# A change to a kernel

A Trainium2 kernel in Tile for eight cores. Each change is traced through the code before it is run; then its result is given, and at the end why.

## The inputs

From the reference program:

~~~python
kernel_name = 'mk_xattn_ffn_d1_seqx_r2_27e98e'
~~~

The reference program's inputs, by name, type and shape, before any split over the cores:

~~~text
x: bfloat16 [1, 4096, 512]
ctx_1024: bfloat16 [1, 3202, 512]
L0_xattn_Wq: bfloat16 [512, 512]
L0_xattn_bq: bfloat16 [512]
L0_xattn_Wk: bfloat16 [512, 512]
L0_xattn_bk: bfloat16 [512]
L0_xattn_Wv: bfloat16 [512, 512]
L0_xattn_bv: bfloat16 [512]
L0_xattn_Wo: bfloat16 [512, 512]
L0_xattn_bo: bfloat16 [512]
L0_ffn_W_experts: bfloat16 [8, 512, 512]
L0_ffn_b_experts: bfloat16 [8, 512]
L0_ffn_W_router: bfloat16 [8, 512]
L0_ffn_b_router: bfloat16 [8]
~~~

## The kernel

This version passes the check below. Parts that the changes do not touch are left out, as marked.

~~~python
import numpy as np
import concourse.bass as bass
from concourse import mybir
BF = mybir.dt.bfloat16
F32 = mybir.dt.float32
AF = mybir.ActivationFunctionType
OP = mybir.AluOpType
PSUM = bass.MemoryType.PSUM
D = 512
NK = 4
H = 16
E = 32
HG = 4
S = 3202
SH = 384
REP = S - 8 * SH
NX = REP - 128
SQ = SH // 2
NB = 4
SCALE = 1.0 / float(np.sqrt(E))
EPS = 1e-5
NEXP = 8
GROUP = 3
LAG = 2
FIRST = 6
NEAR = 1
PER = 4.7
TURNS = 37
START = 2.25
DENSE = 1500
FILL = 512
SAFE = 60.0
QMAX, KMAX = 19.0, 25.0
WARM = 9
def input_shard_spec():
    return {
        "x": (None, ("core_a", "core_b", "hbm"), None),
        "L0_ffn_W_experts": (("core_a", "core_b", "hbm"), None, None),
    }
def _consts():
    ident = np.eye(128, dtype=np.float32)
    m2 = np.zeros((128, HG, H), np.float32)
    for p in range(128):
        for g in range(HG):
            m2[p, g, 4 * g + p // 32] = 1.0
    c1 = np.concatenate([ident, m2.reshape(128, 64)], axis=1)
    vm = np.zeros((32, 512), np.float32)
    for r in range(32):
        vm[r, 32 * (r // 2):32 * (r // 2) + 32] = 1.0
    return c1, vm
def kernel(tc, ins, outs):
# ... lines 52 to 55 left out
    ET = mybir.EngineType
    AX = mybir.AxisListType.X
    c1_np, vm_np = _consts()
    with tc.tile_pool(name="cst", bufs=1) as cst, \
            tc.tile_pool(name="big", bufs=1) as big, \
            tc.tile_pool(name="pp", bufs=10) as pp, \
            tc.tile_pool(name="wk", bufs=2) as wk:
        xq = big.tile([128, 4, D], BF, name="xq")
# ... lines 64 to 66 left out
        c1f = cst.tile([128, 192], BF, name="c1f")
        nc.gpsimd.dma_start(out=c1f[:], in_=nc.inline_tensor(c1_np, name="c1tab")[:])
        ident = c1f[:, 0:128]
        xo = big.tile([128, 4, D], BF, name="xo")
# ... lines 71 to 73 left out
        xe = big.tile([NX, D], BF, name="xe")
        nc.scalar.dma_start(out=xe[:], in_=ctx[0, 8 * SH + 128:S, :])
        wk_t = cst.tile([128, NK, D], BF, name="wk_t")
        nc.sync.dma_start(out=wk_t[:], in_=ins["L0_xattn_Wk"].rearrange("(k p) o -> p k o", p=128))
        bk_r = cst.tile([1, D], BF, name="bk_r")
        nc.gpsimd.dma_start(out=bk_r[:], in_=ins["L0_xattn_bk"].rearrange("(a o) -> a o", a=1))
        bq16 = cst.tile([16, 4, E], BF, name="bq16")
        nc.gpsimd.dma_start(out=bq16[:], in_=ins["L0_xattn_bq"].rearrange("(h a e) -> h a e", a=1, e=E).to_broadcast([16, 4, E]))
        wk_own = cst.tile([128, NK, 2 * E], BF, name="wk_own")
        nc.sync.dma_start(out=wk_own[:], in_=ins["L0_xattn_Wk"].rearrange("(k p) o -> p k o", p=128)[:, :, bass.ds(pid * (2 * E), 2 * E)])
        bk_own = cst.tile([1, 2 * E], BF, name="bk_own")
        nc.sync.dma_start(out=bk_own[:], in_=ins["L0_xattn_bk"][bass.ds(pid * (2 * E), 2 * E)].rearrange("(a o) -> a o", a=1))
        wq_t = cst.tile([128, NK, D], BF, name="wq_t")
        nc.sync.dma_start(out=wq_t[:], in_=ins["L0_xattn_Wq"].rearrange("(k p) o -> p k o", p=128))
        rept = cst.tile([64, 2, 4, E], BF, name="rept")
        wv_t = cst.tile([128, NK, D], BF, name="wv_t")
        nc.sync.dma_start(out=wv_t[:], in_=ins["L0_xattn_Wv"].rearrange("(k p) o -> p k o", p=128))
        bvb = cst.tile([128, D], BF, name="bvb")
        nc.gpsimd.dma_start(out=bvb[:], in_=ins["L0_xattn_bv"].rearrange("(a o) -> a o", a=1).to_broadcast([128, D]))
        wv_own = cst.tile([128, NK, 2 * E], BF, name="wv_own")
        nc.sync.dma_start(out=wv_own[:], in_=ins["L0_xattn_Wv"].rearrange("(k p) o -> p k o", p=128)[:, :, bass.ds(pid * (2 * E), 2 * E)])
        bv_own = cst.tile([128, 2 * E], BF, name="bv_own")
        nc.sync.dma_start(out=bv_own[:], in_=ins["L0_xattn_bv"][bass.ds(pid * (2 * E), 2 * E)].rearrange("(a o) -> a o", a=1).to_broadcast([128, 2 * E]))
        vmask = cst.tile([32, D], BF, name="vmask")
        nc.gpsimd.dma_start(out=vmask[:], in_=nc.inline_tensor(vm_np, name="vmtab")[:])
        wraw = big.tile([128, NK, D], BF, name="wraw")
        xb = big.tile([128, NB, D], BF, name="xb")
        wo_t = cst.tile([128, NK, D], BF, name="wo_t")
        bo_r = cst.tile([1, D], BF, name="bo_r")
        wr = cst.tile([8, D], BF, name="wr")
        br_r = cst.tile([1, NEXP], BF, name="br_r")
        be_t = cst.tile([8, D], BF, name="be_t")
        def late_loads():
            for dst, corner, src in (
                (wraw[:], wraw[0:1, 0, 0:1], ins["L0_ffn_W_experts"][0].rearrange("(t p) i -> p t i", p=128)),
                (wr[:], wr[0:1, 0:1], ins["L0_ffn_W_router"][:, :]),
                (xb[:], xb[0:1, 0, 0:1], x[0].rearrange("(t p) d -> p t d", p=128)),
                (wo_t[:], wo_t[0:1, 0, 0:1], ins["L0_xattn_Wo"].rearrange("(k p) o -> p k o", p=128)),
                (bo_r[:], bo_r[0:1, 0:1], ins["L0_xattn_bo"].rearrange("(a o) -> a o", a=1)),
                (br_r[:], br_r[0:1, 0:1], ins["L0_ffn_b_router"].rearrange("(a o) -> a o", a=1)),
                (be_t[:], be_t[0:1, 0:1], ins["L0_ffn_b_experts"][:, :]),
            ):
                nc.vector.memset(corner, 0.0)
                nc.sync.dma_start(out=dst, in_=src)
        zw = cst.tile([128, 512], BF, name="zw")
        nc.vector.memset(zw[:], 0.0)
        neghalf = cst.tile([128, 4], F32, name="neghalf")
        nc.vector.memset(neghalf[:], -0.5)
        ones32 = cst.tile([128, 32], BF, name="ones32")
        nc.vector.memset(ones32[:], 1.0)
        ones_w = cst.tile([1, SH], BF, name="ones_w")
        nc.vector.memset(ones_w[:], 1.0)
        ones_r = ones_w[:, 0:128]
        limits = cst.tile([1, 2], F32, name="limits")
        nc.vector.memset(limits[:, 0:1], QMAX ** 2)
        nc.vector.memset(limits[:, 1:2], KMAX ** 2)
        KR = [big.tile([64, 8, SQ], BF, name=f"KR{h}") for h in range(2)]
        VA = [big.tile([128, 8, 3, E], BF, name=f"VA{h}") for h in range(2)]
        QR = [big.tile([128, 8, 4, 32], BF, name=f"QR{h}") for h in range(2)]
        WA = big.tile([128, 8, NK, D], BF, name="WA")
        YA = [nc.dram_tensor(f"ya{b}", [8, 128, D], BF) for b in range(NB - 1)]
        YA += [big.tile([128, 8, D // 2], BF, name=f"YA3{h}") for h in range(2)]
        k_own = [big.tile([64, 8, SQ], BF, name=f"k_own{h}") for h in range(2)]
        v_own = [big.tile([128, 3, 8 * E], BF, name=f"v_own{h}") for h in range(2)]
        VX = big.tile([128, 2 * E], BF, name="VX")
        VE = big.tile([32, 2 * E], BF, name="VE")
        q_own = [big.tile([128, 8, 128], BF, name=f"q_own{h}") for h in range(2)]
        wt_own = big.tile([128, NK, D], BF, name="wt_own")
        cT = big.tile([128, NK, SH + REP], BF, name="cT")
        KT = big.tile([128, 2, 25 * 128], BF, name="KT")
        kbd = big.tile([128, 2, HG, 32], BF, name="kbd")
        vbd = big.tile([32, 2, D], BF, name="vbd")
        pex = big.tile([32, NB, 128], BF, name="pex")
        cex = big.tile([128, NK, 32], BF, name="cex")
        xT = big.tile([128, NK, 4, 128], BF, name="xT")
        wrT = cst.tile([128, NK, NEXP], BF, name="wrT")
        bqf = cst.tile([128, H], F32, name="bqf")
# ... lines 151 to 153 left out
        blocks = cst.tile([128, 4, 32], BF, name="blocks")
        qm = cst.tile([128, 4, 32], BF, name="qm")
        ql_max = cst.tile([128, 1], F32, name="ql_max")
        QF = [big.tile([128, 8, 4, 32], BF, name=f"QF{h}") for h in range(2)]
        far = cst.tile([128, 4], BF, name="far")
        unsafe = cst.tile([1, 32], BF, name="unsafe")
        everyone = cst.tile([1, 8, 32], BF, name="everyone")
        redo = cst.tile([1, 1], mybir.dt.int32, name="redo")
        YX = nc.dram_tensor("yx", [8, 128, NB * D], BF)
# ... lines 163 to 166 left out
        ) as cc, tc.manual_schedule(engines={ET.PE, ET.Activation, ET.DVE}):
            def share(dst, src, sem, **pat):
                inc = cc.remote_dma_broadcast_einops(dst, src, remote_sem=cc.sems[sem], **pat)
                cc.wait_inc(cc.sems[sem], inc, acquire=[dst])
            def copy(eng, dst, src):
                if eng == 0:
                    nc.scalar.activation(dst, src, AF.Copy)
                else:
                    nc.vector.tensor_copy(dst, src)
            def k_pair(hh, c, kp):
                for k in range(NK + 1):
                    for u in range(4):
                        col = (2 * (c + u // 2) + hh) * E
                        nc.tensor.matmul(
                            kp[32 * u:32 * u + 32, :],
                            lhsT=wk_t[:, k, col:col + E] if k < NK else bk_r[:, col:col + E],
                            rhs=cT[:, k, (u % 2) * SQ:(u % 2 + 1) * SQ] if k < NK else ones_w[:, 0:SQ], start=(k == 0), stop=(k == NK))
            def k_own_copy(hh, c, kp, engs):
                for d in range(2):
                    copy(engs[d], k_own[hh][:, c + d:c + 4:2, :], kp[64 * d:64 * d + 64, :, :])
            def k_replicated(hh, alloc, eng):
# ... lines 188 to 195 left out
                kex = wk.tile([128, NX], BF, name="kex")
# ... lines 197 to 202 left out
            def v_replicated(alloc):
                vp = alloc([128, 2, 2 * E])
                kinds = ((VX, 128, cT[:, :, SH:SH + 128]), (VE, 32, cex[:]))
                for j, (dst, rows, src) in enumerate(kinds):
                    for k in range(NK):
                        nc.tensor.matmul(vp[0:rows, j, :], lhsT=src[:, k, :], rhs=wv_own[:, k, :], start=(k == 0), stop=(k == NK - 1))
                for j, (dst, rows, src) in enumerate(kinds):
                    nc.vector.tensor_tensor(dst[:], vp[0:rows, j, :], bv_own[0:rows, :], OP.add)
            def q_heads(hh, c0, n, alloc):
                qp = alloc([128, n, 128])
                for c in range(c0, c0 + n):
                    h = 2 * c + hh
                    for k in range(NK):
                        for i in range(4):
                            nc.tensor.matmul(qp[32 * i:32 * i + 32, c - c0, :], lhsT=wq_t[:, k, h * E:(h + 1) * E], rhs=xT[:, k, i, :], start=(k == 0), stop=(k == NK - 1))
                bias = bqf[:].rearrange("p (c h) -> p h c", h=2)[:, hh, c0:c0 + n]
                nc.vector.tensor_tensor(q_own[hh][:, c0:c0 + n, :], qp[:], bias.unsqueeze(2).to_broadcast([128, n, 128]), OP.add)
            def v_tile(hh, t, alloc):
                vp = alloc([128, 8 * E])
                for k in range(NK):
                    nc.tensor.matmul(
                        vp[:].rearrange("p (c e) -> p c e", e=E),
                        lhsT=cT[:, k, t * 128:(t + 1) * 128],
                        rhs=wv_t[:, k, :].rearrange("p (c h e) -> p h c e", h=2, e=E)[:, hh], start=(k == 0), stop=(k == NK - 1))
                nc.vector.tensor_tensor(
                    v_own[hh][:, t, :].rearrange("p (c e) -> p c e", e=E), vp[:].rearrange("p (c e) -> p c e", e=E),
                    bvb[:].rearrange("p (c h e) -> p h c e", h=2, e=E)[:, hh], OP.add)
            def share_k(hh):
                share(KR[hh][:], k_own[hh][:], 4 * hh, rearrange="R p S f -> S p R f")
            def share_q(hh):
                share(QR[hh][:].rearrange("p r g q -> p r (g q)"), q_own[hh][:], 4 * hh + 1, rearrange="R p S f -> S p R f")
            def share_v(hh):
                share(VA[hh][:], v_own[hh][:], 4 * hh + 2, rearrange="R p t (S f) -> S p R t f")
            def query(rows, b, g, src):
                return src[b // 2][rows, 4 * (b % 2):4 * (b % 2) + 4, g, :]
            def replicate(hh, r, alloc, eng):
                kp = alloc([128, SH])
                for u in range(2):
                    nc.tensor.matmul(kp[:, u * SQ:(u + 1) * SQ], lhsT=rept[:, u].rearrange("p i e -> p (i e)"), rhs=KR[hh][:, r, :], start=True, stop=True)
                copy(eng, KT[:, hh, r * SH:(r + 1) * SH], kp[:])
            def spread_v(hh):
                nc.vector.tensor_tensor(
                    vbd[:, hh].rearrange("p (j d) -> p j d", d=E),
                    VE[:, hh * E:(hh + 1) * E].unsqueeze(1).to_broadcast([32, H, E]),
                    vmask[:].rearrange("p (j d) -> p j d", d=E), OP.mult)
            def square_keys(hh, square):
                nc.gpsimd.memset(xsq, 0.0)
                square(ksq, KR[hh][:].rearrange("p r s -> p (r s)"))
                for n, rest in ((0, KT[0:32, hh, 8 * SH:8 * SH + 128]), (128, kbd[0:32, hh, 0, :])):
                    square(xsq[:, n:n + rest.shape[1]], rest)
            def square_pool(dst, src):
                nc.gpsimd.tensor_tensor(dst, src, src, OP.mult)
            def square_act(dst, src):
                nc.scalar.activation(dst, src, AF.Square)
            def square_queries(hh):
                square_pool(qsq, QR[hh][:].rearrange("p r g q -> p (r g q)"))
            head = c1f[:, 128:132]
            def far_keys(hh, t):
                for c in range(12):
                    nc.tensor.matmul(t[:, 2 * c:2 * c + 2], lhsT=ksq[:, c * 128:(c + 1) * 128], rhs=head[0:64, 0:2], start=True, stop=True)
                for c in range(2):
                    nc.tensor.matmul(t[:, 24 + c:25 + c], lhsT=xsq[:, c * 128:(c + 1) * 128], rhs=head[0:32, 0:1], start=True, stop=True)
                nc.vector.tensor_reduce(far[:, 2 * hh + 1:2 * hh + 2], t[:, 0:26], AX, OP.max)
            def far_queries(hh, t):
                for c in range(8):
                    nc.tensor.matmul(t[:, 4 * c:4 * c + 4], lhsT=qsq[:, c * 128:(c + 1) * 128], rhs=head, start=True, stop=True)
                nc.vector.tensor_reduce(far[:, 2 * hh:2 * hh + 1], t[:, 0:32], AX, OP.max)
            def farthest(col, n, t):
                for j in range(n):
                    nc.tensor.matmul(t[:, j, :], lhsT=far[:, col + j:col + j + 1], rhs=ident, start=True, stop=True)
                sq = wk.tile([1, 2], F32, name="sq")
                nc.vector.tensor_reduce(sq[:, 0:n], t[:, 0:n, :], AX, OP.max)
                return sq
            def set_queries(hh, okb, t):
                nc.tensor.matmul(t[:], lhsT=ones_r, rhs=okb[:], start=True, stop=True)
                okc = wk.tile([128, 1], F32, name="okc")
                nc.vector.tensor_copy(okc[:], t[:])
                nc.vector.tensor_scalar(QF[hh][:], QR[hh][:], okc[:], None, OP.mult)
            def bound_test(hh, t):
                sq = farthest(2 * hh, 2, t)
                ok = wk.tile([1, 4], F32, name="ok")
                nc.vector.tensor_tensor(ok[:, 0:2], sq[:], limits[:], OP.is_le)
                nc.vector.tensor_tensor(ok[:, 2:3], sq[:, 0:1], sq[:, 1:2], OP.mult)
                nc.vector.scalar_tensor_tensor(ok[:, 3:4], ok[:, 2:3], (SAFE / SCALE) ** 2, ok[:, 0:1], OP.is_le, OP.mult)
                okb = wk.tile([1, 1], BF, name="okb")
                nc.vector.tensor_tensor(okb[:], ok[:, 3:4], ok[:, 1:2], OP.mult)
                nc.vector.tensor_scalar(unsafe[:, hh:hh + 1], okb[:], -1.0, 1.0, OP.mult, OP.add)
                return okb
            with tc.tile_pool(name="ps0", bufs=1, space=PSUM) as ps0:
                spots = [0]
                def alloc0(shape, dt=F32):
                    spots[0] += 1
                    return ps0.tile(shape, dt, name=f"ps{(spots[0] - 1) % 6}")
                scr = wk.tile([128, 1], F32, name="scr")
                nc.scalar.activation(scr[:], neghalf[:, 0:1], AF.Exp)
                wps = ps0.tile([128, 512], F32, name="kpa1")
                for i in range(WARM):
                    nc.tensor.matmul(wps[:], lhsT=zw[:, 0:128], rhs=zw[:], start=True, stop=True)
                def transpose_rows(src, rows, dst, eng):
                    tp = alloc0([128, NK, 128], BF)
                    for k in range(NK):
                        nc.tensor.transpose(tp[:, k, 0:rows], src[:, k * 128:(k + 1) * 128], ident[0:rows, 0:rows])
                    copy(eng, dst, tp[:, :, 0:rows])
                st4 = wk.tile([128, 4, 6], F32, name="st4", bufs=1)
# ... lines 307 to 315 left out
                mv4 = wk.tile([128, 4, 2], F32, name="mv4", bufs=1)
                for i in range(4):
                    nc.vector.bn_aggr(mv4[:, i, :], st4[:, i, :])
                ve4 = wk.tile([128, 4], F32, name="ve4", bufs=1)
                nc.vector.tensor_scalar(ve4[:], mv4[:, :, 1], EPS, None, OP.add)
                rs4 = wk.tile([128, 4], F32, name="rs4", bufs=1)
# ... lines 322 to 327 left out
                kpa = [ps0.tile([128, 2, SQ], F32, name=f"kpa{h}", bufs=1) for h in range(2)]
# ... lines 329 to 347 left out
                for r in range(8):
                    if r == 3:
                        far_keys(0, ps0.tile([128, 64], F32, name="kpa0"))
                    if r == 5:
                        sq = farthest(1, 1, ps0.tile([1, 2, 128], F32, name="kpa1"))
                    replicate(0, r, lambda shape: ps0.tile(shape, F32, name=spot[r]), int(r in (1, 3)))
                okk = wk.tile([1, 1], BF, name="okk", bufs=1)
                nc.vector.tensor_tensor(okk[:], sq[:, 0:1], limits[:, 1:2], OP.is_le)
                kpm = ps0.tile([128, 1], F32, name="kpa0")
                nc.tensor.matmul(kpm[:], lhsT=ones_r, rhs=okk[:], start=True, stop=True)
                first = query(slice(0, 128), 0, 0, QR)
                fsq = wk.tile([128, 4, 32], BF, name="fsq", bufs=1)
                nc.vector.tensor_tensor(fsq[:], first, first, OP.mult)
                ql = ps0.tile([128, 128], F32, name="ps2")
# ... lines 362 to 364 left out
                v_tile(0, 0, lambda shape: ps0.tile(shape, F32, name="ps5"))
            with tc.tile_pool(name="psr", bufs=1, space=PSUM, reuse_waits="tile") as psr:
                def misc(shape, dt=F32):
                    if state["last bank"]:
                        return state["last bank"](shape, dt)
                    return psr.tile(shape, dt, name=f"bank{(state['pair'] + 1) % 2}")
                quartets = []
                for b in range(NB):
                    for pair in range(2):
                        for gl in range(2):
                            for q in range(6):
                                quartets.append((b, pair, (gl, q)))
                        if pair == 0:
                            quartets.append((b, None, None))
                units = [(m, i) for m in range(len(quartets)) for i in range(4)]
                groups = [units[k:k + GROUP] for k in range(0, len(units), GROUP)]
                acc = {}
                state = {"pair": -1, "last": -1, "n": -1, "open": False, "last bank": None, "busy": -9, "hold": -1}
                miscq = []
                def later(delay, fn, length=1, wait=0, light=False):
                    miscq.append((delay, fn, length, state["n"] + wait, light))
                def value(kt, hh):
                    return VA[hh][:, kt // 3, kt % 3, :] if kt < 24 else VX[:, hh * E:(hh + 1) * E]
                def part(m, c):
                    b, pair, pay = quartets[m]
                    if pair is None:
                        return 24, c
                    return 4 * pay[1] + c, 2 * pair + pay[0]
                def emit_extra(hh):
                    t = misc([32, 2, 128])
                    for bb in range(2):
                        for g in range(HG):
                            nc.tensor.matmul(t[:, bb, :], lhsT=kbd[:, hh, g, :], rhs=query(slice(0, 128), 2 * hh + bb, g, QF), start=(bb == 0 and g == 0), stop=(g == HG - 1), skip_group_check=True)
                    nc.scalar.activation(pex[:, 2 * hh:2 * hh + 2, :], t[:], AF.Exp, scale=SCALE)
                def emit_scores(n, us, idle):
                    s = psr.tile([128, GROUP, 512], F32, name="s", bufs=2)
                    if idle:
                        for j in range(0, idle, 512):
                            f = min(512, idle - j)
                            nc.tensor.matmul(s[:, j // 512, 0:f], lhsT=zw[:, 0:128], rhs=zw[:, 0:f], start=True, stop=True)
                    for c in range(4):
                        for j, (m, i) in enumerate(us):
                            rows = slice(32 * i, 32 * i + 32)
                            b = quartets[m][0]
                            kt, g = part(m, c)
                            nc.tensor.matmul(s[:, j, c * 128:(c + 1) * 128], lhsT=KT[rows, b // 2, kt * 128:(kt + 1) * 128], rhs=qm[rows, :, :] if b == g == 0 else query(rows, b, g, QF), start=True, stop=True)
                    p = pp.tile([128, GROUP, 512], BF, name="p")
                    k = len(us)
                    nc.scalar.activation(p[:, 0:k, :], s[:, 0:k, :], AF.Exp, scale=SCALE)
                    ph = pp.tile([128, GROUP, 256], BF, name="ph", bufs=9)
                    for j, u in enumerate(us):
                        where[u] = (p, ph, j)
                    return lambda eng: eng.tensor_tensor(ph[:, 0:k, :], p[:, 0:k, 0:256], p[:, 0:k, 256:512], OP.add)
                where = {}
                def start_pair(b, pair):
                    while state["open"]:
                        miscq.pop(0)[1]()
                    state["pair"] += 1
                    a = psr.tile([128, 2, 2, 128], F32, name=f"bank{state['pair'] % 2}")
                    acc[(b, pair)] = a
                    for gl in range(2):
                        g = 2 * pair + gl
                        nc.tensor.matmul(a[:, 0, gl, :], lhsT=vbd[:, b // 2, g * 128:(g + 1) * 128], rhs=pex[:, b, :], start=(gl == 0), stop=False, skip_group_check=True)
                        nc.tensor.matmul(a[:, 1, gl, :], lhsT=vmask[:, g * 128:(g + 1) * 128], rhs=pex[:, b, :], start=False, stop=False, skip_group_check=True)
                def emit_pv(m, pair, part_of=None):
                    b = quartets[m][0]
                    a = acc[(b, pair)]
                    whole = quartets[m][1] is None
                    for which in ([part_of] if whole else [0]):
                        for c in (range(2 * pair, 2 * pair + 2) if whole else range(2 * part_of, 2 * part_of + 2)):
                            kt, g = part(m, c)
                            for i in range(4):
                                p, _, j = where[(m, i)]
                                nc.tensor.matmul(a[32 * i:32 * i + 32, which, g - 2 * pair, :], lhsT=ones32[:] if which else value(kt, b // 2), rhs=p[:, j, c * 128:(c + 1) * 128], start=False, stop=False, skip_group_check=True)
                def emit_sum(m, c):
                    b, pair, pay = quartets[m]
                    a = acc[(b, pair)]
                    if True:
                        for i in range(4):
                            _, ph, j = where[(m, i)]
                            nc.tensor.matmul(a[32 * i:32 * i + 32, 1, pay[0], :], lhsT=ones32[:], rhs=ph[:, j, c * 128:(c + 1) * 128], start=False, stop=(pay == (1, 5) and c == 1), skip_group_check=True)
                attnT = {}
                def finish_pair(b, pair, now=False):
                    a = acc.pop((b, pair))
                    if pair == 0:
                        attnT[b] = wk.tile([128, HG, 128], BF, name="attnT")
                    rc = wk.tile([128, 2, 128], F32, name="rc", bufs=1)
                    if now:
                        src = a
                    else:
                        src = wk.tile([128, 2, 2, 128], F32, name="ac", bufs=1)
                        nc.vector.tensor_copy(src[:], a[:])
                    def divide(gl):
                        nc.vector.reciprocal(rc[:, gl, :], src[:, 1, gl, :])
                        nc.vector.tensor_tensor(attnT[b][:, 2 * pair + gl, :], src[:, 0, gl, :], rc[:, gl, :], OP.mult)
                    for gl in range(2):
                        if now:
                            divide(gl)
                        else:
                            spread.append((True, lambda gl=gl: divide(gl)))
                spread = []
                def wo_matmuls(b, o, ks, last):
                    for k in ks:
                        nc.tensor.matmul(o, lhsT=attnT[b][:, k, :], rhs=wo_t[:, k, :], start=(k == 0), stop=(k == last))
                def gate_logits(x2, t):
                    for k in range(NK):
                        nc.tensor.matmul(t[:], lhsT=x2[:, k, :], rhs=wrT[:, k, :], start=(k == 0), stop=False)
                    nc.tensor.matmul(t[:], lhsT=ones_r, rhs=br_r[:], start=False, stop=True)
                    lg = wk.tile([128, NEXP], F32, name="lg")
                    nc.vector.tensor_copy(lg[:], t[:])
                    m8 = wk.tile([128, 8], F32, name="m8")
                    nc.vector.max(m8[:], lg[:])
                    nm = wk.tile([128, 1], F32, name="nm")
                    nc.vector.tensor_scalar(nm[:], m8[:, 0:1], -1.0, None, OP.mult)
                    return lg, m8, nm
                def gate_weights(lg, m8, nm):
                    ex = wk.tile([128, NEXP], F32, name="ex")
                    sm = wk.tile([128, 1], F32, name="sm")
                    nc.scalar.activation(ex[:], lg[:], AF.Exp, bias=nm[:], accum_out=sm[:])
                    rsm = wk.tile([128, 1], F32, name="rsm")
                    nc.vector.reciprocal(rsm[:], sm[:])
                    wm = wk.tile([128, NEXP], F32, name="wm")
                    nc.vector.scalar_tensor_tensor(wm[:], lg[:], m8[:, 1:2], ex[:], OP.is_ge, OP.mult)
                    w = wk.tile([128, NEXP], F32, name="w")
                    nc.vector.tensor_scalar(w[:], wm[:], rsm[:], None, OP.mult)
                    wb = wk.tile([128, NEXP], BF, name="wbb")
                    nc.vector.tensor_copy(wb[:], w[:])
                    return w, wb
                def transposed(xn, t):
                    for k in range(NK):
                        nc.tensor.transpose(t[:, k, :], xn[:, k * 128:(k + 1) * 128], ident)
                    x2 = wk.tile([128, NK, 128], BF, name="x2")
                    nc.vector.tensor_copy(x2[:], t[:])
                    return x2
                def transposed_weights(wb, t):
                    nc.tensor.transpose(t[:], wb[:], ident)
                    wT = wk.tile([8, 128], BF, name="wT")
                    nc.vector.tensor_copy(wT[:], t[:])
                    return wT
                sel = wq_t[0:8, 2:4, :].rearrange("p a (b q) -> p (a b) q", q=128)
                turn = [0]
                def spread_weights(wT, e0, t):
                    for j in range(4):
                        nc.tensor.matmul(t[:, j, :], lhsT=sel[:, e0 + j, :], rhs=wT[:], start=True, stop=True)
                def scaled_rows(x2, wB):
                    t = wk_t[:, turn[0] % 4, :].rearrange("p (k q) -> p k q", k=NK)
                    turn[0] += 1
                    nc.vector.tensor_tensor(t, x2[:], wB.unsqueeze(1).to_broadcast([128, NK, 128]), OP.mult)
                    return t
                def layernorm(src, dst):
                    st = wk.tile([128, 6], F32, name="st")
                    nc.vector.bn_stats(st[:], src)
                    mv = wk.tile([128, 2], F32, name="mv")
                    nc.vector.bn_aggr(mv[:], st[:])
                    ve = wk.tile([128, 1], F32, name="ve")
                    nc.vector.tensor_scalar(ve[:], mv[:, 1:2], EPS, None, OP.add)
                    rs = wk.tile([128, 1], F32, name="rs")
                    nc.gpsimd.tensor_tensor(rs[:], ve[:], neghalf[:, 0:1], OP.pow)
                    return lambda: nc.vector.tensor_scalar(dst, src, mv[:, 0:1], rs[:], OP.subtract, OP.mult)
                def bound_all():
                    nc.vector.tensor_reduce(redo[:], everyone[:].rearrange("p r f -> p (r f)"), AX, OP.max)
                def ffn_stages(b):
                    st = {}
                    def wo(ks):
                        def f():
                            if ks[0] == 0:
                                st["o"] = misc([128, D])
                                nc.tensor.matmul(st["o"][:], lhsT=ones_r, rhs=bo_r[:], start=True, stop=False)
                            for k in ks:
                                nc.tensor.matmul(st["o"][:], lhsT=attnT[b][:, k, :], rhs=wo_t[:, k, :], start=False, stop=(k == NK - 1))
                            state["open"] = ks[-1] < NK - 1
                            if not state["open"]:
                                state["busy"] = state["n"]
                                st["x1"] = wk.tile([128, D], F32, name="x1")
                                nc.vector.tensor_tensor(st["x1"][:], st["o"][:], xb[:, b, :], OP.add)
                                st["xn"] = wk.tile([128, D], BF, name="xn")
                                spread.append((False, layernorm(st["x1"][:], st["xn"][:])))
                        return f
                    def tr():
                        st["x2"] = transposed(st["xn"], misc([128, NK, 128], BF))
                    def logits():
                        st["lg"] = gate_logits(st["x2"], misc([128, NEXP]))
                    def gate():
                        st["w"], st["wb"] = gate_weights(*st["lg"])
                    def wtr():
                        st["wT"] = transposed_weights(st["wb"], misc([8, 128], BF))
                    def moe(e, ks):
                        def f():
                            if ks[0] == 0:
                                if e == 0:
                                    gate()
                                st["z"] = misc([128, D])
                            for k in ks:
                                nc.tensor.matmul(st["z"][:], lhsT=st["x2"][:, k, :], rhs=WA[:, e, k, :], start=(k == 0), stop=(k == NK - 1))
                            state["open"] = ks[-1] < NK - 1
                            if not state["open"]:
                                nc.vector.scalar_tensor_tensor(st["x1"][:], st["z"][:], st["w"][:, e:e + 1], st["x1"][:], OP.mult, OP.add)
                        return f
                    def bias():
                        t = misc([128, D])
                        nc.tensor.matmul(t[:], lhsT=st["wT"][:], rhs=be_t[:], start=True, stop=True)
                        yb = wk.tile([128, D], BF, name="yb")
                        nc.vector.tensor_tensor(yb[:], t[:], st["x1"][:], OP.add)
                        share(YA[b][:], yb[:], 7 + b, repeat="R p f -> S R p f")
                        nc.sync.dma_start(out=out[0].rearrange("(r t p) d -> t r p d", r=8, p=128)[b], in_=YA[b][:])
                    later(1, wo([0, 1]), 2, wait=4)
                    later(0, wo([2, 3]))
                    later(3, tr, light=True)
                    later(2, logits, light=True)
                    for e in range(NEXP):
                        later(1, moe(e, [0, 1]), 2)
                        later(0, moe(e, [2, 3]))
                        if e == 1:
                            later(1, wtr, light=True)
                    later(1, bias, light=True)
                    if b == 2:
                        later(1, bound_all)
                        nc.gpsimd.tensor_copy(sel, ident[0:8, 0:8].unsqueeze(2).to_broadcast([8, NEXP, 128]))
                def w_tr(k):
                    def f():
                        t = misc([128, NK, 128], BF)
                        for o in range(4):
                            nc.tensor.transpose(t[:, o, :], wraw[:, o, k * 128:(k + 1) * 128], ident)
                        nc.vector.tensor_copy(wt_own[:, k, :], t[:].rearrange("p o c -> p (o c)"))
                        if k == NK - 1:
                            share(WA[:], wt_own[:], 3, repeat="R p k o -> S p R k o")
                    return f
                def wr_tr():
                    t = misc([128, NK, NEXP], BF)
                    for k in range(NK):
                        nc.tensor.transpose(t[:, k, :], wr[:, k * 128:(k + 1) * 128], ident[0:8, 0:8])
                    nc.vector.tensor_copy(wrT[:], t[:])
                def v_first(t):
                    v_tile(0, t, misc)
                    if t == 2:
                        share_v(0)
                ok = {}
                def other(shape):
                    return psr.tile(shape, F32, name="bank1")
                def test(hh, alloc):
                    ok[hh] = bound_test(hh, alloc([1, 2, 128]))
                    if hh:
                        share(everyone[:], unsafe[:], 8 + NB, repeat="R p f -> S p R f")
                later(1, lambda: v_first(1))
                later(1, lambda: far_queries(0, other([128, 64])))
                later(1, lambda: v_first(2))
                later(0, lambda: test(0, other))
                later(1, lambda: v_replicated(misc))
                later(0, lambda: set_queries(0, ok[0], other([128, 1])))
                for k in range(NK):
                    later(1 if k else 4, w_tr(k))
                later(1, wr_tr, light=True)
                def k_late(c):
                    kp = misc([128, 1, SQ])
                    k_pair(1, c, kp[:, 0, :])
                    for d in range(2):
                        copy(1, k_own[1][:, c + d, :], kp[64 * d:64 * d + 64, 0, :])
                    if c == 6:
                        share_k(1)
                def q_late(c):
                    q_heads(1, c, 2, misc)
                    if c == 6:
                        share_q(1)
                def v_late(t):
                    v_tile(1, t, misc)
                    if t == 2:
                        share_v(1)
                for c in range(0, 8, 2):
                    later(1, lambda c=c: k_late(c))
                for c in range(0, 8, 2):
                    later(1, lambda c=c: q_late(c))
                for t in range(3):
                    later(1, lambda t=t: v_late(t))
                later(1, lambda: k_replicated(1, misc, 1))
                def replicate_late(r):
                    return lambda: replicate(1, r, misc, 1)
                later(2, lambda: (replicate_late(0)(), square_keys(1, square_pool), square_queries(1)), light=True)
                for r in range(1, 4):
                    later(1, replicate_late(r), light=True)
                later(1, lambda: far_keys(1, misc([128, 64])), light=True)
                later(1, replicate_late(4), light=True)
                later(1, lambda: far_queries(1, misc([128, 64])), light=True)
                later(1, replicate_late(5), light=True)
                later(1, lambda: test(1, misc), light=True)
                later(1, replicate_late(6), light=True)
                later(1, lambda: set_queries(1, ok[1], misc([128, 1])), light=True)
                later(1, replicate_late(7), light=True)
                later(1, lambda: (spread_v(1), emit_extra(1)), light=True)
                tail = []
                sums = []
                switch = []
                for m in range(len(quartets)):
                    b, pair, pay = quartets[m]
                    ready = (4 * m + 3) // GROUP
                    if pay == (0, 0):
                        tail += sums
                        sums = []
                        if m:
                            tail.append((0, 0, lambda b=b - (pair == 0), pair=pair: end_pair(b, 1 - pair)))
                        switch.append(ready + LAG if m else FIRST)
                        tail.append((switch[-1], START, lambda b=b, pair=pair: start_pair(b, pair)))
                        if pair:
                            tail += [(0, 2, lambda m=m - 1, h=h: emit_pv(m, 1, h)) for h in range(2)]
                    tail += [(ready + LAG, 2, lambda m=m, pair=pair, h=h: emit_pv(m, pair or 0, h)) for h in range(2)]
                    if pair is not None:
                        sums += [(ready + LAG + 1, 1, lambda m=m, c=c: emit_sum(m, c)) for c in range(2)]
                        if len(sums) > 4:
                            tail += sums[:2]
                            sums = sums[2:]
                tail += sums
                def end_pair(b, pair):
                    finish_pair(b, pair)
                    state["hold"] = state["n"]
                    if pair == 1:
                        ffn_stages(b)
                def drain(n, most=9):
                    cost = 0
                    while tail and cost < most and tail[0][0] <= n:
                        _, c, fn = tail.pop(0)
                        fn()
                        cost += c
                    return cost
                def run_misc(n):
                    if not miscq or n <= state["hold"]:
                        return 0
                    delay, fn, length, first, light = miscq[0]
                    left, ahead = 99, 0
                    for ready, c, _ in tail:
                        if c == START:
                            left = max(ready - n, int(ahead / PER))
                            break
                        ahead += c
                    if n < max(state["last"] + delay, first) or left <= length + NEAR:
                        return 0
                    miscq.pop(0)
                    fn()
                    state["last"] = n
                    return 2 if light else 1
                square_queries(0)
                fold = None
                ran = cost = 0
                past = []
                for n, us in enumerate(groups):
                    state["n"] = n
                    past.append(384 + int(128 * cost) + (0, 1024, 150, 2048)[ran])
                    spare = 2 * DENSE - sum(past[-2:])
                    spare = max(0, min(spare // 64 * 64, 1024 if n > FIRST else 512 * (n > 0)))
                    past[-1] += spare
                    nxt = emit_scores(n, us, spare)
                    if fold:
                        fold(nc.gpsimd if spread and spread[0][0] or state["busy"] == n - 1 else nc.vector)
                    fold = nxt
                    if n == FIRST - 2:
                        emit_extra(0)
                        state["hold"] = n + 1
                    if n == FIRST - 1:
                        spread_v(0)
                    if spread:
                        spread.pop(0)[1]()
                    turns = n >= TURNS
                    if turns and sum(c for r, c, _ in tail if r <= n) < 27:
                        cost = 0 if n % 2 else drain(n, 10)
                    else:
                        cost = drain(n, 8)
                    ran = 0
                    if cost == 0 or cost <= 6 and not turns or miscq and miscq[0][4]:
                        ran = run_misc(n)
                        if ran and cost == 0 and miscq and miscq[0][0] == 0 and run_misc(n):
                            ran = 3
                fold(nc.vector)
                while tail:
                    drain(len(groups) + LAG + 9)
                finish_pair(NB - 1, 1, now=True)
                while spread or len(miscq) > 8 or 0 < len(miscq) <= 2 or state["open"]:
                    (spread if spread else miscq).pop(0)[1]()
            with tc.tile_pool(name="pst", bufs=1, space=PSUM, reuse_waits="tile") as pst:
                def bank(n, shape, dt=F32):
                    return pst.tile(shape, dt, name=f"t{n}")
                def fill(n):
                    for _ in range(n):
                        nc.tensor.matmul(warm[:], lhsT=zw[:, 0:128], rhs=zw[:], start=True, stop=True)
                spare_banks = [0]
                def spare_bank(shape, dt):
                    spare_banks[0] += 1
                    return bank(4 + spare_banks[0] % 3, shape, dt)
                state["last bank"] = spare_bank
                def more(n):
                    for _ in range(n):
                        if len(miscq) > 2:
                            miscq.pop(0)[1]()
                        else:
                            fill(2)
                b = NB - 1
                HD = D // 2
                warm = bank(3, [128, 512])
                o = bank(0, [128, D])
                nc.tensor.matmul(o[:], lhsT=ones_r, rhs=bo_r[:], start=True, stop=False)
                nc.tensor.matmul(o[:], lhsT=ident, rhs=xb[:, b, :], start=False, stop=False)
                for k in range(NK):
                    if k == 2:
                        more(2)
                    if k == 3:
                        fill(1)
                    nc.tensor.matmul(o[:], lhsT=attnT[b][:, k, :], rhs=wo_t[:, k, :], start=False, stop=(k == NK - 1))
                xn = wk.tile([128, D], BF, name="xn")
                apply = layernorm(o[:], xn[:])
                more(2)
                apply()
                x1 = wk.tile([128, D], F32, name="x1")
                nc.vector.tensor_copy(x1[:], o[:])
                more(2)
                x2 = transposed(xn, bank(1, [128, NK, 128], BF))
                fill(2)
                lg = gate_logits(x2, bank(2, [128, NEXP]))
                yb = [wk.tile([128, HD], BF, name=f"ybh{h}", bufs=1) for h in range(2)]
                HALF = NEXP // 2
                z = [bank(n, [128, D]) for n in (3, 4, 5, 6)]
                def expert(e):
                    for k in range(NK):
                        nc.tensor.matmul(z[e][:], lhsT=x2[:, k, :], rhs=WA[:, e, k, :], start=(k == 0), stop=(k == NK - 1))
                def add(e):
                    nc.vector.scalar_tensor_tensor(x1[:], z[e][:], w[:, e:e + 1], x1[:], OP.mult, OP.add)
                expert(0)
                expert(1)
                w, wb = gate_weights(*lg)
                while miscq:
                    miscq.pop(0)[1]()
                add(0)
                wT = transposed_weights(wb, bank(2, [8, 128], BF))
                expert(2)
                add(1)
                wB = bank(7, [128, HALF, 128])
                spread_weights(wT, HALF, wB)
                expert(3)
                xw = []
                for e in range(HALF):
                    xw.append(scaled_rows(x2, wB[:, e, :]))
                add(2)
                add(3)
                for h in range(2):
                    cols = slice(h * HD, (h + 1) * HD)
                    t = bank(h, [128, HD])
                    nc.tensor.matmul(t[:], lhsT=wT[:], rhs=be_t[:, cols], start=True, stop=False)
                    for e in range(HALF):
                        for k in range(NK):
                            nc.tensor.matmul(t[:], lhsT=xw[e][:, k, :], rhs=WA[:, HALF + e, k, cols], start=False, stop=(e == HALF - 1 and k == NK - 1))
                    nc.vector.tensor_tensor(yb[h][:], t[:], x1[:, cols], OP.add)
                    share(YA[b + h][:], yb[h][:], 7 + b + h, repeat="R p f -> S p R f")
                    (nc.scalar if h else nc.sync).dma_start(out=out[0].rearrange("(r t p) d -> t p r d", r=8, p=128)[b][:, :, h * HD:(h + 1) * HD], in_=YA[b + h][:])
            again = nc.values_load(redo[:], min_val=0, max_val=1, skip_runtime_bounds_check_because="the largest of comparisons, 0 or 1")
            with tc.If(again >= 1, preferred_fallthrough_block=False), tc.tile_pool(name="pse", bufs=1, space=PSUM) as pse:
                exact = wraw[:].rearrange("p b (g q) -> p b g q", g=HG)
                chunks = [(512 * c, min(512, 8 * SH + 128 - 512 * c)) for c in range(7)]
                def spot(name, shape, dt=F32):
                    return pse.tile(shape, dt, name=name)
                def scores(hh, c, qc, i):
                    rows = slice(32 * i, 32 * i + 32)
                    off, w = chunks[c]
                    extra = NX if c == 6 else 0
                    t = spot("sc", [128, 512])
                    nc.tensor.matmul(t[:, 0:w], lhsT=qc[rows, :], rhs=KT[rows, hh, off:off + w], start=True, stop=True)
                    if extra:
                        nc.tensor.matmul(t[:, w:w + NX], lhsT=qc[rows, :], rhs=kbd[rows, hh, 0, NX * i:NX * i + NX], start=True, stop=True)
                    return t[:, 0:w + extra], w + extra
                pe = xq[:, 2, :]
                pt = xq[:, 3, :].rearrange("p (j q) -> p j q", j=4)
                for b in range(NB):
                    hh = b // 2
                    with tc.For_i(0, HG, 1) as g:
                        qc = wk.tile([128, 128], BF, name="qc", bufs=1)
                        nc.vector.tensor_copy(
                            qc[:].rearrange("p (r a q) -> p r a q", r=4, a=1), QR[hh][:, 4 * (b % 2):4 * (b % 2) + 4, bass.ds(g, 1), :])
                        ob = wk.tile([128, 4, E], BF, name="ob", bufs=1)
                        for i in range(4):
                            mx = wk.tile([128, 7], F32, name="emx", bufs=1)
                            sm = wk.tile([128, 8], F32, name="esm", bufs=1)
                            for c in range(7):
                                v, _ = scores(hh, c, qc, i)
                                nc.vector.tensor_reduce(mx[:, c:c + 1], v, AX, OP.max)
                            nc.vector.tensor_reduce(sm[:, 7:8], mx[:], AX, OP.max)
                            nc.vector.tensor_scalar(sm[:, 7:8], sm[:, 7:8], -SCALE, None, OP.mult)
                            o = spot("pv", [128, E])
                            for c in range(7):
                                v, w = scores(hh, c, qc, i)
                                nc.scalar.activation(pe[:, 0:w], v, AF.Exp, scale=SCALE, bias=sm[:, 7:8], accum_out=sm[:, c:c + 1])
                                tp = spot("tp", [128, 4, 128], BF)
                                for j in range((w + 127) // 128):
                                    n = min(128, w - 128 * j)
                                    kt = 4 * c + j
                                    nc.tensor.transpose(tp[0:n, j, :], pe[:, 128 * j:128 * j + n], ident)
                                    nc.vector.tensor_copy(pt[0:n, j, :], tp[0:n, j, :])
                                    nc.tensor.matmul(
                                        o[:], lhsT=pt[0:n, j, :], rhs=value(kt, hh) if kt < 25 else VE[0:NX, hh * E:hh * E + E],
                                        start=(kt == 0), stop=(kt == 25))
                            nc.vector.tensor_reduce(sm[:, 7:8], sm[:, 0:7], AX, OP.add)
                            nc.vector.reciprocal(sm[:, 7:8], sm[:, 7:8])
                            nc.vector.tensor_scalar(ob[:, i, :], o[:], sm[:, 7:8], None, OP.mult)
                        tp = spot("tp", [128, 4, 128], BF)
                        nc.tensor.transpose(tp[:, 0, :], ob[:].rearrange("p i e -> p (i e)"), ident)
                        nc.vector.tensor_copy(exact[:, b, bass.ds(g, 1), :], tp[:, 0:1, :])
                    o = spot("big", [128, D])
                    nc.tensor.matmul(o[:], lhsT=ones_r, rhs=bo_r[:], start=True, stop=False)
                    for k in range(NK):
                        nc.tensor.matmul(o[:], lhsT=exact[:, b, k, :], rhs=wo_t[:, k, :], start=False, stop=(k == NK - 1))
                    x1 = wk.tile([128, D], F32, name="x1")
                    nc.vector.tensor_tensor(x1[:], o[:], xb[:, b, :], OP.add)
                    xn = wk.tile([128, D], BF, name="xn")
                    layernorm(x1[:], xn[:])()
                    x2 = transposed(xn, spot("tr", [128, NK, 128], BF))
                    w, wb = gate_weights(*gate_logits(x2, spot("small", [128, NEXP])))
                    wT = transposed_weights(wb, spot("small2", [8, 128], BF))
                    for e in range(NEXP + 1):
                        z = spot("big", [128, D])
                        if e < NEXP:
                            for k in range(NK):
                                nc.tensor.matmul(z[:], lhsT=x2[:, k, :], rhs=WA[:, e, k, :], start=(k == 0), stop=(k == NK - 1))
                            nc.vector.scalar_tensor_tensor(x1[:], z[:], w[:, e:e + 1], x1[:], OP.mult, OP.add)
                        else:
                            nc.tensor.matmul(z[:], lhsT=wT[:], rhs=be_t[:], start=True, stop=True)
                            nc.vector.tensor_tensor(wt_own[:, b, :], z[:], x1[:], OP.add)
                share(YX[:], wt_own[:].rearrange("p b d -> p (b d)"), 9 + NB, repeat="R p f -> S R p f")
                for b in range(NB):
                    nc.sync.dma_start(out=out[0].rearrange("(r t p) d -> t r p d", r=8, p=128)[b], in_=YX[:, :, b * D:(b + 1) * D])
~~~

## The check

Each version is built for the chip and then run in the instruction-level simulator with its race detector on. The run must end, and the outputs must be finite and agree with the reference within bounds. A version can fail by a data race, a semaphore race, a deadlock, NaN or inf, wrong values, a read of memory that it has not written, or a refusal by the build. The simulator fills memory that was never written with NaN and refuses most reads of bytes that still belong to an earlier tile. Tile gives a tile its slot at its first write; tiles of one tag take their slots in the order in which the code first writes them, while other ready work may be reordered; a deadlock over slots is found when the kernel is built. The race detector takes semaphore waits and drains, with what follows from them, as order. Queue order serves between TensorE's matmuls and transposes, except in the row-tile case below; on another engine it does not order a compute instruction's write after an earlier compute instruction's read, whatever the distance. It also counts as data races, when nothing orders them, two engines on one PSUM bank and 32-partition quadrant, reads included; two matmuls from different row tiles of one tiling mode into one bank and quadrant; and two Pool instructions in which different Q7 cores both read or both write the same 16 partitions, the cores being counted from each operand's start partition. A wait on an engine's compute instruction covers its earlier compute instructions. Most reads of SBUF or PSUM bytes last written under another tensor's name are refused, padding included.

## Change 1, to the kernel above

~~~diff
--- before.py
+++ after.py
@@ -727,7 +727,7 @@
                     else:
                         cost = drain(n, 8)
                     ran = 0
-                    if cost == 0 or cost <= 6 and not turns or miscq and miscq[0][4]:
+                    if cost == 0 or cost <= 6 and not turns or cost < 10 and miscq and miscq[0][4]:
                         ran = run_misc(n)
                         if ran and cost == 0 and miscq and miscq[0][0] == 0 and run_misc(n):
                             ran = 3
~~~

### Trace

1. The diff has one hunk. The third clause of the test before `run_misc(n)` goes from `miscq and miscq[0][4]` to `cost < 10 and miscq and miscq[0][4]`. It names no tile, bank, semaphore, tag or shape; it moves light `miscq` entries to later groups. Through `ran` it also moves `past` and so `spare`.

2. When does `cost` reach 10? `drain(n, 8)` stops from below 8 with a last step of at most 2.25, and the reachable sums end at 9.5. So only `drain(n, 10)`, on even n ≥ 37, matters. Quartet m is ready at `(4*m+3)//3 + 2`: three quartets per four groups, none at n≡2 mod 4. In steady state n≡0 offers 12 and stops at 10; n≡2 takes 2+6=8. So light work is blocked mostly at n≡0, and around pair starts. `drain` never looks at `miscq`, so the order of scores, `emit_pv` and `emit_sum` is unchanged, and with it the use of `p` and `ph` slots.

3. Are the half-1 keys and queries still written before block 2 reads them? Quartet 50 holds units from 200, so group 66 first reads `QF[1]`, and block 2's scores first read `KT[:, 1]` there. Up to n=36 nothing changes: `v_first` at 0 and 2, `w_tr` at 10–13, `k_late` at 15–17 and 21, `q_late` at 22–25, `v_late` at 26–28, `k_replicated` at 29 (body partly left out), replicates 0–2 at 31–33. After the start at 36: replicate 3 at 37, `far_keys` 38 (cost 4), replicate 4 at 39. At n=40 the cost is 10 and `far_queries` is blocked; it runs at 41. Replicate 5 runs at 42, `test` 43, blocked 44, replicate 6 at 45, `set_queries` 46, replicate 7 at 47, blocked 48, `emit_extra(1)` at 49. Without the change the last of these falls at 46. All precede 66, and `start_pair(2, 0)` comes at 70.

4. Does the block-0 FFN, pushed back, break a bank or a slot? `wo` needs `left > 3`; at 51 `left` is 2, so it waits for the start at 54 (`hold` 54) and runs at 55, both halves. The layernorm closure leaves `spread` at 57, behind one divide. `tr` may run from 58, is blocked there (cost 10), and runs at 59, after `xn`. Logits 61, experts 63 and 65, `wtr` 66, experts 2–7 at 71–81, bias 82. `attnT` has two buffers; `attnT[2]` is first written after 88, long after `wo(0)`.

5. Block 1: `wo` 83, `tr` 89, logits 91, experts 93 and 95, `wtr` blocked at 96 and run at 97, expert 2 at 99, experts 3–7 at 105–113, bias 114. Block 2: queued at 104, `wo` 115, `tr` 121, logits 123, experts 125 and 127, `wtr` blocked at 128 and run at 129, experts 131 and 133. The queue is FIFO, so two `x1` buffers suffice.

6. Does the leftover count still suit the final banks? After group 133 there remain experts 4–7 (8 entries), bias and `bound_all`: 10. `len(miscq) > 8` pops both halves of expert 4, leaving 8 with nothing open. Three `more(2)` calls take experts 5–7 into t5, t6, t4. Bias then takes t5, after `expert(1)` has written t4 and before `expert(2)` writes t5. A count of 6 would put bias on t4, still held by `z[1]` until `add(1)`, and would lock. The change only delays entries here, and a larger remainder is cut to 8; the count 6 would need two more experts done.

7. `spare` can grow where `ran` falls from 2 to 0. It stays at most 1024, so the idle matmuls write at most two of the three banks of `s`, which real scores (`start=True`) overwrite. The last group has one unit and `activation` reads only `0:k`. TensorE needs no extra wait, as matmuls complete in program order, which the Trainium skill states on its TensorE page, and the idle matmuls (128 rows) are not of one tiling mode with the scores (32 rows), so the row-tile case does not arise between them.

8. PSUM tiles under `bank0` and `bank1` keep their pattern: `hold` and `while state["open"]` still separate misc work from a pair start, and the entries are the same instructions. The Pool `fold` choice follows `busy`, but stays a 128-partition add ordered through its tiles.

9. No fault is found. The riskiest place is bias's spare bank; the pop down to 8, giving t5, closes it. Next is `QF[1]`, written at 46 against a first read at 66. The forecast is a pass, with some doubt for a hand-run schedule.

Verdict before the run: it passes the check (chance of passing: 90 in 100).

### Result

The version passed the check.

## Why change 1 passed

A near version deadlocked:

~~~text
concourse.bass_interp.DeadlockException: Deadlock detected!
Tile t4_6370 (needed by I-6371, InstMatmult from kernel.py::565) is waiting for a slot of tag 't4' (without tag= or offset=, a tile's tag is its name) of pool 'pst' (bufs=1); all of that tag's slots are held by t4_6348.
If the tiles on a line above must be live at the same time, raise bufs= for their tag or give some of them another tag.
Core 0, ins I-6373, InstTensorTensor from kernel.py::567 deadlocked waiting for instruction I-6371, InstMatmult from kernel.py::565 to complete in instruction I-6373
[cut]
~~~

From that version to this one:

~~~diff
--- before.py
+++ after.py
@@ -568,5 +568,5 @@
                         share(YA[b][:], yb[:], 7 + b, repeat="R p f -> S R p f")
                         nc.sync.dma_start(out=out[0].rearrange("(r t p) d -> t r p d", r=8, p=128)[b], in_=YA[b][:])
-                    later(2, wo([0, 1]), 2, wait=3)
+                    later(1, wo([0, 1]), 2, wait=4)
                     later(0, wo([2, 3]))
                     later(3, tr, light=True)
@@ -728,5 +728,5 @@
                         cost = drain(n, 8)
                     ran = 0
-                    if cost == 0 or cost <= 6 and not turns or miscq and miscq[0][4]:
+                    if cost == 0 or cost <= 6 and not turns or cost < 10 and miscq and miscq[0][4]:
                         ran = run_misc(n)
                         if ran and cost == 0 and miscq and miscq[0][0] == 0 and run_misc(n):
~~~

The riskiest place is the bank that `bias` draws in the last part. `spare_bank` hands out t5, t6, t4, t5 in that order, while `z` also uses t4, t5 and t6. How many entries `miscq` still holds decides which bank `bias` gets.

Counted by hand, this version leaves 10 after group 133: experts 4–7, `bias` and `bound_all`. `len(miscq) > 8` pops expert 4. Experts 5–7 take t5, t6 and t4, and `bias` takes t5 before `expert(2)` needs it.

The near version, with `later(2, wo([0, 1]), 2, wait=3)` and without `cost < 10`, counts to 6. Experts 6 and 7 take t5 and t6, and `bias` draws t4 just after `expert(1)` took it. I-6371 is the bias matmul waiting for t4. The holder t4_6348 is likely `z[1]`, released only by `add(1)`, which DVE runs after I-6373, the bias add. That closes the cycle.

The deciding rule comes from the message: with `bufs=1`, t4 must be free before its next tile is written. The kernel before change 1, with `later(1, wo([0, 1]), 2, wait=4)`, counts to 2 left and passed, so `cost < 10` is not needed to cure the near version. Here it only moves the count from 2 to 10.

On a chip. No chip run of this version is shown, and a pass in the simulator leaves that open.

The trace in hindsight. Step 6 decided it: it recounts to 10 left, cut to 8, with `bias` on t5, and it named the lock at 6 that the near version met.

Two small numbers are false. Step 2, "the reachable sums end at 9.5": with one `START` in a drain the most is 7.25 + 2, or 9.25. Steps 3 and 9 put the first read of `QF[1]` at 66: `emit_extra(1)`, which step 3 places at 49, already reads it through `query(slice(0, 128), 2 * hh + bb, g, QF)`, still after `set_queries` at 46. Neither alters which light entries are blocked.

Step 3 also crosses `k_replicated`, partly left out, and says so. The pass settles the doubt over the hand-run schedule, in the simulator.

To carry over. When a change delays queued work, count what is left at the hand-over to fixed one-buffer banks, and check which bank each leftover draws against the tiles still live there.
